# Graph-adjacency aggregation of projected node features, residual add and layer norm

A Trainium2 kernel in raw Bass, and a series of changes to it. Each change is traced through the code, then its result is given.

For each of eight batches the kernel projects sixteen 128-row tiles of `x` with both halves of the weights, then aggregates the projected rows with the adjacency matrix, adds the residual and normalises each row. The first two tiles are projected with plain fp32 matmuls from staged weights; later tiles use a split into top and rest, with a `main_ps` product, a `cross_ps` product and an algebraically exact recombination on the vector engine. During batch 0 the adjacency arrives in 64 chunks, which the scalar engine casts to int8 and the vector engine sums into `deg_part` so that the tensor engine can form the degrees. Every engine has its own instruction block, loops over the same batches, and is ordered against the others only by counting semaphores. Buffers such as `x_raw`, `x_hi`, `x_df` and `agg_ps` come in pairs, and the staged weights and first tiles borrow buffers that get their own use later.

## The reference

~~~python
import numpy as np
import jax
import jax.numpy as jnp
def _softmax(x, axis=-1):
    return jax.nn.softmax(x, axis=axis)
def _gelu(x):
    return jax.nn.gelu(x, approximate=True)
def _silu(x):
    return jax.nn.silu(x)
def _sigmoid(x):
    return jax.nn.sigmoid(x)
def _layernorm(x, axis=-1, eps=1e-5):
    m = jnp.mean(x, axis=axis, keepdims=True)
    v = jnp.var(x, axis=axis, keepdims=True)
    return (x - m) / jnp.sqrt(v + eps)
def _scatter_add(tgt, idx, src, axis=0):
    return tgt.at[idx].add(src)
def _segment_sum(src, seg, n):
    return jax.ops.segment_sum(src, seg, n)
kernel_name = 'mk_adj_resnorm_d1_adj_512_8852c8'
def setup_inputs(seed: int = 0):
    np.random.seed(seed)
    _w = jnp.asarray
    def _rec_inputs():
        import jax
        import jax.numpy as jnp
        _gk = jax.random.key(seed)
        x = -0.000929 + 1 * jax.random.normal(jax.random.fold_in(_gk, 1), (8, 2048, 512), jnp.float32)
        _a = jax.random.bernoulli(jax.random.fold_in(_gk, 2), 0.0078125, (2048, 2048))
        adj = _a.astype(jnp.int32)
        return x, adj
    x, adj = _rec_inputs()
    def _L0_gnn_setup():
        import jax, jax.numpy as jnp
        import numpy as np
        B, K, DIN, DOUT = (32, 64, 512, 512)
        key = jax.random.key(seed)
        k1, k2, k3, k4 = jax.random.split(key, 4)
        x = jax.random.normal(k1, (B, K, DIN), dtype=jnp.float32)
        adj = jax.random.randint(k2, (K, K), 0, 2, dtype=jnp.int32)
        W = jax.random.normal(k3, (DOUT, 2 * DIN), dtype=jnp.float32) * 0.02
        b = jax.random.normal(k4, (DOUT,), dtype=jnp.float32) * 0.02
        return {'x': x, 'adj': adj, 'W': W, 'b': b}
    _L0_gnn_all = _L0_gnn_setup()
    _L0_gnn_in = {k: v for k, v in _L0_gnn_all.items() if k in ('W', 'b', )}
    del _L0_gnn_all
    return {
        "x": x,
        "adj": adj,
        "L0_gnn_W": _L0_gnn_in["W"],
        "L0_gnn_b": _L0_gnn_in["b"],
    }
def reference(x, adj, L0_gnn_W, L0_gnn_b):
    import jax
    import jax.numpy as jnp
    def _L0_gnn_ref(x, adj, W, b):
        import jax, jax.numpy as jnp
        import numpy as np
        B, K, DIN, DOUT = (32, 64, 512, 512)
        Din = x.shape[-1]
        Wi, Wj = (W[:, :Din], W[:, Din:])
        mi = jnp.einsum('bkd,od->bko', x, Wi)
        mj = jnp.einsum('bkd,od->bko', x, Wj)
        a = adj.astype(x.dtype)
        deg = a.sum(axis=1)
        out = deg[None, :, None] * (mi + b) + jnp.einsum('ij,bjo->bio', a, mj)
        return out
    x = _layernorm(x + _L0_gnn_ref(x, adj, L0_gnn_W, L0_gnn_b), axis=-1)
    return x
_drawn_inputs = setup_inputs
def setup_inputs(seed=0):
    import zlib
    import numpy as np
    out = dict(_drawn_inputs(seed))
    spreads = {}
    factors = {}
    for name, (base, spread) in spreads.items():
        noise = np.random.default_rng([zlib.crc32(name.encode()), seed]).standard_normal(out[name].shape)
        drawn = base * np.exp(spread * noise) if base else spread * noise
        out[name] = jnp.asarray(drawn.astype(out[name].dtype))
    for name, factor in factors.items():
        out[name] = (out[name] * factor).astype(out[name].dtype)
    return out
~~~

## The kernel

This version passes the check below.

~~~python
import concourse.bass as bass
from concourse import mybir
from contextlib import ExitStack
def bass_adj_resnorm(nc, x, xt, adjt, wt, b, out):
    fp32 = mybir.dt.float32
    fp32r = mybir.dt.float32r
    bf16 = mybir.dt.bfloat16
    i32 = mybir.dt.int32
    u32 = mybir.dt.uint32
    i8 = mybir.dt.int8
    ALU = mybir.AluOpType
    ACT = mybir.ActivationFunctionType
    AX = mybir.AxisListType
    NB, N, D = x.shape
    DO = wt.shape[2]
    P = 128
    NT = N // P
    DK = D // P
    IB = N // DO
    TPB = DO // P
    GT = 4
    AB = 4
    NG = NT // GT
    NP = NT // 2
    TILES = NB * NT
    WARM_UP = 28
    NATIVE = 2
    LN = 7
    EPS = 1e-5
    HI_BITS = 0xFFFFF000
    S = 4096.0
    x_tiles = x.rearrange("b (t p) d -> (b t) p d", p=P)
    out_tiles = out.rearrange("b (t p) d -> (b t) p d", p=P)
    ctx = ExitStack()
    with ctx:
        def sb(name, shape, dt):
            return ctx.enter_context(nc.sbuf_tensor(name, shape, dt))
        def pb(name):
            return ctx.enter_context(nc.psum_tensor(name, [P, 512], fp32))
        def sem(name):
            return ctx.enter_context(nc.semaphore(name))
        mi_dram = nc.dram_tensor("mi_dram", [TILES, P, DO], fp32, kind="Internal").ap()
        adjT8 = sb("adjT8", [P, NT, N], i8)
        adjT = [sb(f"adjT{s}", [P, NT, P], fp32r) for s in range(2)]
        mj_hi = sb("mj_hi", [P, NT, DO], fp32r)
        mj_lo = sb("mj_lo", [P, NT, DO], fp32r)
        W_hi = sb("W_hi", [P, 2 * DK, DO], fp32r)
        W_lo = sb("W_lo", [P, 2 * DK, DO], fp32r)
        W_df = sb("W_df", [P, 2 * DK, DO], fp32r)
        x_raw = [sb(f"x_raw{s}", [P, D], fp32) for s in range(2)]
        x_top = sb("x_top", [P, D], fp32)
        x_hi = [sb(f"x_hi{s}", [P, D], fp32r) for s in range(2)]
        x_lo = [sb(f"x_lo{s}", [P, D], fp32r) for s in range(2)]
        x_df = [sb(f"x_df{s}", [P, D], fp32r) for s in range(2)]
        cross = [sb(f"cross{h}", [P, DO], fp32) for h in range(2)]
        mj = sb("mj", [P, DO], fp32)
        mi = sb("mi", [P, DO], fp32)
        mi_in = [sb(f"mi_in{s}", [P, DO], fp32) for s in range(2)]
        r = [sb(f"r{s}", [P, D], fp32) for s in range(GT)]
        adj_in = [sb(f"adj_in{s}", [P, DO], i32) for s in range(AB)]
        deg_part = [sb(f"deg_part{s}", [P, DO], fp32r) for s in range(2)]
        bias = sb("bias", [P, DO], fp32)
        deg = sb("deg", [P, NT], fp32)
        ones = sb("ones", [P, 2], fp32r)
        warm = sb("warm", [P, P], bf16)
        stats = sb("stats", [P, 6], fp32)
        mean_var = sb("mean_var", [P, 2], fp32)
        var_eps = sb("var_eps", [P, 1], fp32)
        std = sb("std", [P, 1], fp32)
        inv0 = sb("inv0", [P, 1], fp32)
        newton = sb("newton", [P, 2], fp32)
        inv_std = sb("inv_std", [P, 1], fp32)
        main_ps = [pb(f"main_ps{h}") for h in range(2)]
        cross_ps = [pb(f"cross_ps{h}") for h in range(2)]
        agg_ps = [pb(f"agg_ps{s}") for s in range(2)]
        deg_ps = pb("deg_ps")
        w_stage = [r[0], r[1], r[2], r[3], mi_in[0], mi_in[1], x_top, mi]
        scratch = [adjT8[:, 2 * q:2 * q + 2, N // 2:N].bitcast(fp32) for q in range(NT // 2)]
        w_top = scratch
        x_first = [adj_in[2][:, :].bitcast(fp32), adj_in[3][:, :].bitcast(fp32)]
        def halves(ap):
            return ap.rearrange("p (a d) -> p a d", a=2)
        w_loaded = [sem(f"w_loaded{c}") for c in range(2 * DK)]
        w_top_ready = sem("w_top_ready")
        w_hi_ready = sem("w_hi_ready")
        w_lo_ready = sem("w_lo_ready")
        w_ready = sem("w_ready")
        x_first_loaded = [sem(f"x_first_loaded{s}") for s in range(NATIVE)]
        b_loaded = sem("b_loaded")
        x_loaded = [sem(f"x_loaded{s}") for s in range(2)]
        x_top_ready = sem("x_top_ready")
        x_rest_ready = sem("x_rest_ready")
        x_parts_ready = sem("x_parts_ready")
        x_df_ready = sem("x_df_ready")
        cross_done = sem("cross_done")
        cross_ready = sem("cross_ready")
        main_done = sem("main_done")
        mj_ready = sem("mj_ready")
        mj_hi_ready = sem("mj_hi_ready")
        mj_lo_ready = sem("mj_lo_ready")
        mi_ready = sem("mi_ready")
        mi_stored = sem("mi_stored")
        mi_loaded = [sem(f"mi_loaded{s}") for s in range(2)]
        r_loaded = [sem(f"r_loaded{s}") for s in range(GT)]
        adj_loaded = [sem(f"adj_loaded{s}") for s in range(AB)]
        adj_cast = sem("adj_cast")
        deg_part_ready = sem("deg_part_ready")
        deg_in_psum = sem("deg_in_psum")
        deg_ready = sem("deg_ready")
        adjT_ready = sem("adjT_ready")
        zeroed = sem("zeroed")
        mib_ready = sem("mib_ready")
        res_ready = sem("res_ready")
        agg_done = sem("agg_done")
        sum_ready = sem("sum_ready")
        ln_step = sem("ln_step")
        std_ready = sem("std_ready")
        norm_ready = sem("norm_ready")
        out_stored = [sem(f"out_stored{s}") for s in range(GT)]
        block = ctx.enter_context(nc.Block())
        CHUNKS = IB * NT
        PROJ_CHUNKS = [0, 0, 2, 2, 2, 2, 2, 2, 2, 2, 2, 2, 2, 2, 2, 2]
        AGG_CHUNKS = [4, 3, 3, 3, 3, 4, 4, 4, 4, 4, 0, 0, 0, 0, 0, 0]
        def proj_chunks(t):
            first = sum(PROJ_CHUNKS[:t])
            return range(first, first + PROJ_CHUNKS[t])
        def agg_chunks(i):
            first = sum(PROJ_CHUNKS) + sum(AGG_CHUNKS[:i])
            return range(first, first + AGG_CHUNKS[i])
        def over_batches(eng, batch):
            batch(0)
            with eng.Fori(1, NB - 1) as bt:
                batch(bt)
            batch(NB - 1)
        def over_groups(eng, zero, final, group):
            if zero:
                for g in range(NG):
                    group(g)
            elif final:
                with eng.Fori(0, NG - 1) as g:
                    group(g)
                group(NG - 1)
            else:
                with eng.Fori(0, NG) as g:
                    group(g)
        def known(*v):
            return all(isinstance(a, int) for a in v)
        @block.sync
        def _(sp):
            def load_chunk(c):
                if c >= AB:
                    sp.wait_ge(adj_cast, c - AB + 1)
                    sp.wait_ge(deg_part_ready, c - AB + 1)
                sp.dma_start(adj_in[c % AB][:, :], adjt[c // NT, c % NT]).then_inc(adj_loaded[c % AB], 16)
            def store_mi(n):
                sp.wait_ge(mi_ready, n + 1)
                sp.dma_start(mi_dram[n], mi[:, :]).then_inc(mi_stored, 16)
            sp.dma_start(x_first[0], xt[0]).then_inc(x_first_loaded[0], 16)
            for c in range(DK, 2 * DK):
                sp.dma_start(w_stage[c][:, :], wt[c]).then_inc(w_loaded[c], 16)
            sp.dma_start(x_first[1], xt[1]).then_inc(x_first_loaded[1], 16)
            for c in range(DK):
                sp.dma_start(w_stage[c][:, :], wt[c]).then_inc(w_loaded[c], 16)
            for s in range(2):
                sp.dma_start(x_raw[s][:, :], xt[NATIVE + s]).then_inc(x_loaded[s], 16)
            sp.dma_start(bias[:, :], b.partition_broadcast(P)).then_inc(b_loaded, 16)
            for c in range(2):
                load_chunk(c)
            for n in range(NATIVE):
                sp.wait_ge(main_done, NATIVE + n + 1)
                load_chunk(2 + n)
                store_mi(n)
            def load_mi(m, u):
                sp.dma_start(mi_in[u % 2][:, :], mi_dram[m]).then_inc(mi_loaded[u % 2], 16)
            def load_r(m, u):
                sp.dma_start(r[u][:, :], x_tiles[m]).then_inc(r_loaded[u], 16)
            def batch(bt):
                zero = known(bt) and bt == 0
                base = NT * bt
                def proj(g):
                    for u in range(GT):
                        if zero and GT * g + u < NATIVE:
                            continue
                        if zero:
                            for c in proj_chunks(GT * g + u):
                                load_chunk(c + AB)
                        store_mi(base + GT * g + u)
                over_groups(sp, zero, False, proj)
                sp.wait_ge(mi_stored, 16 * (base + 2))
                for u in range(2):
                    load_mi(base + u, u)
                for u in range(GT - 1):
                    if not zero:
                        sp.wait_ge(out_stored[u], 16 * NG * bt)
                    load_r(base + u, u)
                def agg(g):
                    for u in range(GT):
                        i = GT * g + u
                        m = base + i
                        begin = known(g) and g == 0
                        ending = known(g) and g == NG - 1
                        if begin and u == 0:
                            sp.wait_ge(mi_stored, 16 * (base + NT))
                        if not (ending and u >= GT - 2):
                            sp.wait_ge(res_ready, m + 1)
                            load_mi(m + 2, u)
                        if not (ending and u >= 1):
                            if not (zero and begin and u == 0):
                                sp.wait_ge(out_stored[(u + 3) % GT], 16 * (NG * bt + g + (u + 3) // GT))
                            load_r(m + 3, (u + 3) % GT)
                        if zero:
                            for c in agg_chunks(i):
                                if c + AB < CHUNKS:
                                    load_chunk(c + AB)
                        sp.wait_ge(norm_ready, m + 1)
                        sp.dma_start(out_tiles[m], r[u][:, :]).then_inc(out_stored[u], 16)
                agg(0)
                if zero:
                    for g in range(1, NG - 1):
                        agg(g)
                else:
                    with sp.Fori(1, NG - 1) as g:
                        agg(g)
                agg(NG - 1)
            over_batches(sp, batch)
            for u in range(GT):
                sp.wait_ge(out_stored[u], 16 * NG * NB)
        @block.gpsimd
        def _(pool):
            pool.memset(warm[:, :], 0.0).then_inc(zeroed, 1)
            pool.memset(ones[:, :].bitcast(fp32), 1.0).then_inc(zeroed, 1)
            def add_bias(m, u, turn):
                pool.wait_ge(mi_loaded[u % 2], turn)
                pool.tensor_tensor(mi_in[u % 2][:, :], mi_in[u % 2][:, :], bias[:, :], ALU.add).then_inc(mib_ready, 1)
            def batch(bt):
                zero = known(bt) and bt == 0
                if zero:
                    pool.wait_ge(b_loaded, 16)
                with pool.Fori(0, NP) as k:
                    for u in range(2):
                        add_bias(NT * bt + 2 * k + u, u, 16 * (NP * bt + k + 1))
            over_batches(pool, batch)
        @block.tensor
        def _(pe):
            def project_native(n, h):
                into = main_ps[h] if n == 0 else cross_ps[h]
                if h == 0:
                    pe.wait_ge(x_first_loaded[n], 16)
                for k in range(DK):
                    c = (1 - h) * DK + k
                    if n == 0:
                        pe.wait_ge(w_loaded[c], 16)
                    last = nc.tensor.matmul(into[:, :], x_first[n][:, k * P:(k + 1) * P], w_stage[c][:, :],
                                            start=(k == 0), stop=(k == DK - 1))
                last.then_inc(main_done, 1)
            def project(n, s, h, first):
                half = 1 - h
                if first:
                    pe.wait_ge(w_ready, (h + 1) * DK)
                if h == 0:
                    pe.wait_ge(x_df_ready, n - NATIVE + 1)
                if first:
                    pe.wait_ge(mj_ready if h == 0 else mi_ready, NATIVE)
                else:
                    pe.wait_ge(cross_ready, 2 * (n - NATIVE) - 1 + h)
                for k in range(DK):
                    last = nc.tensor.matmul(cross_ps[h][:, :], x_df[s][:, k * P:(k + 1) * P],
                                            W_df[:, half * DK + k, :], start=(k == 0), stop=(k == DK - 1))
                last.then_inc(cross_done, 1)
                if first:
                    pe.wait_ge(w_hi_ready, (h + 1) * DK)
                    pe.wait_ge(w_lo_ready, (h + 1) * DK)
                if h == 0:
                    pe.wait_ge(x_parts_ready, 2 * (n - NATIVE) + 2)
                pe.wait_ge(mj_ready if h == 0 else mi_ready, n)
                for k in range(DK):
                    nc.tensor.matmul(main_ps[h][:, :], x_hi[s][:, k * P:(k + 1) * P],
                                     W_hi[:, half * DK + k, :], start=(k == 0), stop=False)
                    last = nc.tensor.matmul(main_ps[h][:, :], x_lo[s][:, k * P:(k + 1) * P],
                                            W_lo[:, half * DK + k, :], start=False, stop=(k == DK - 1))
                last.then_inc(main_done, 1)
            def degrees(q):
                pe.wait_ge(deg_part_ready, NT * (q + 1))
                for t in range(TPB):
                    last = nc.tensor.matmul(deg_ps[:, 2 * t:2 * t + 2], deg_part[q % 2][:, t * P:(t + 1) * P], ones[:, :],
                                            start=True, stop=True)
                last.then_inc(deg_in_psum, 1)
            def aggregate(bt, i, s, first, wait_free):
                m = NT * bt + i
                if wait_free:
                    pe.wait_ge(sum_ready, m - 1)
                pe.wait_ge(adjT_ready, m + 1)
                if first:
                    pe.wait_ge(mj_lo_ready, NT * bt + NT - 1 - NATIVE)
                for j in range(NT):
                    if first and j == NT - 1:
                        pe.wait_ge(mj_lo_ready, NT * bt + NT - NATIVE)
                    for part in (mj_hi, mj_lo):
                        last = nc.tensor.matmul(agg_ps[s][:, :], adjT[s][:, j, :], part[:, j, :],
                                                start=(j == 0 and part is mj_hi),
                                                stop=(j == NT - 1 and part is mj_lo))
                last.then_inc(agg_done, 1)
            def batch(bt):
                zero = known(bt) and bt == 0
                final = known(bt) and bt == NB - 1
                def proj(g):
                    for u in range(GT):
                        if zero and GT * g + u < NATIVE:
                            continue
                        n = NT * bt + GT * g + u
                        for h in range(2):
                            project(n, u % 2, h, zero and GT * g + u == NATIVE)
                            if zero and g == 2 and u == 3 and h == 0:
                                degrees(0)
                over_groups(pe, zero, False, proj)
                if zero:
                    for i in range(NT):
                        if i == 2:
                            degrees(1)
                        if i == 7:
                            degrees(2)
                        if i == 11:
                            degrees(3)
                        aggregate(0, i, i % 2, i == 0, i >= 2)
                else:
                    for i in range(2):
                        aggregate(bt, i, i, i == 0, True)
                    with pe.Fori(1, NP) as k:
                        for i in range(2):
                            aggregate(bt, 2 * k + i, i, False, True)
            pe.wait_ge(zeroed, 2)
            with pe.Fori(0, WARM_UP // 4) as _:
                for _ in range(4):
                    nc.tensor.matmul(agg_ps[0][:, 0:P], warm[:, :], warm[:, :], start=True, stop=True)
            for h in range(2):
                for n in range(NATIVE):
                    project_native(n, h)
            over_batches(pe, batch)
        @block.scalar
        def _(act):
            def copy_w_hi(c, order):
                act.wait_ge(w_top_ready, order + 1)
                nc.scalar.activation(halves(W_hi[:, c, :]), w_top[order], ACT.Copy).then_inc(w_hi_ready, 1)
            def native_mj_hi(n):
                act.wait_ge(main_done, n + 1)
                nc.scalar.activation(mj_hi[:, n, :], (main_ps if n == 0 else cross_ps)[0][:, :],
                                     ACT.Copy).then_inc(mj_hi_ready, 1)
            def native_mi(n):
                act.wait_ge(main_done, NATIVE + n + 1)
                if n:
                    act.wait_ge(mi_stored, 16 * n)
                nc.scalar.activation(mi[:, :], (main_ps if n == 0 else cross_ps)[1][:, :],
                                     ACT.Copy).then_inc(mi_ready, 1)
            def parts(n, s):
                act.wait_ge(x_top_ready, n - NATIVE + 1)
                if not (known(n) and n < NATIVE + 2):
                    act.wait_ge(main_done, 2 * n - 2)
                nc.scalar.activation(x_hi[s][:, :], x_top[:, :], ACT.Copy).then_inc(x_parts_ready, 1)
                act.wait_ge(x_rest_ready, n - NATIVE + 1)
                nc.scalar.activation(x_lo[s][:, :], x_raw[s][:, :], ACT.Copy, scale=S).then_inc(x_parts_ready, 1)
            def load_x(n, s):
                act.wait_ge(x_parts_ready, 2 * (n - NATIVE) - 2)
                act.wait_ge(x_df_ready, n - NATIVE - 1)
                act.dma_start(x_raw[s][:, :], xt[n]).then_inc(x_loaded[s], 16)
            def take_cross(n, h):
                act.wait_ge(cross_done, 2 * (n - NATIVE) + 1 + h)
                act.wait_ge(mj_ready if h == 0 else mi_ready, n)
                nc.scalar.activation(cross[h][:, :], cross_ps[h][:, :], ACT.Copy).then_inc(cross_ready, 1)
            def top_of_mj(n, t):
                act.wait_ge(mj_ready, n + 1)
                nc.scalar.activation(mj_hi[:, bass.ds(t, 1), :].rearrange("p t d -> p (t d)"), mj[:, :],
                                     ACT.Copy).then_inc(mj_hi_ready, 1)
            def cast_chunk(c):
                s = c % AB
                act.wait_ge(adj_loaded[s], 16 * (c // AB + 1))
                q, j = c // NT, c % NT
                nc.scalar.activation(adjT8[:, j, q * DO:(q + 1) * DO], adj_in[s][:, :], ACT.Copy).then_inc(adj_cast, 1)
            def widen(i, s, chunks):
                if chunks is not None:
                    act.wait_ge(adj_cast, chunks)
                nc.scalar.activation(adjT[s][:, :, :], adjT8[:, :, bass.ds(i * P, P)], ACT.Copy).then_inc(adjT_ready, 1)
            def root(m):
                act.wait_ge(ln_step, LN * m + 3)
                nc.scalar.activation(std[:, :], var_eps[:, :], ACT.Sqrt).then_inc(std_ready, 1)
            for order in range(DK):
                copy_w_hi(DK + order, order)
            native_mj_hi(0)
            copy_w_hi(0, DK)
            native_mj_hi(1)
            parts(NATIVE, 0)
            load_x(NATIVE + 2, 0)
            native_mi(0)
            for order in range(1, DK):
                copy_w_hi(order, DK + order)
            native_mi(1)
            def batch(bt):
                zero = known(bt) and bt == 0
                final = known(bt) and bt == NB - 1
                def proj(g):
                    last_group = known(g) and g == NG - 1
                    for u in range(GT):
                        t = GT * g + u
                        n = NT * bt + t
                        if zero and t < NATIVE:
                            continue
                        if not (final and last_group and u == GT - 1):
                            parts(n + 1, (u + 1) % 2)
                        take_cross(n, 0)
                        if not (final and last_group and u >= GT - 3):
                            load_x(n + 3, (u + 1) % 2)
                        if zero:
                            for c in proj_chunks(t)[:-1]:
                                cast_chunk(c)
                        take_cross(n, 1)
                        top_of_mj(n, t)
                        if zero:
                            cast_chunk(proj_chunks(t)[-1])
                        if last_group and u in (0, 2):
                            widen(u // 2, u // 2, NT if zero else None)
                over_groups(act, zero, True, proj)
                if zero:
                    for i in range(NT):
                        for c in agg_chunks(i):
                            cast_chunk(c)
                        if i < NT - 2:
                            act.wait_ge(agg_done, i + 1)
                            widen(i + 2, i % 2, NT * ((i + 2) // TPB + 1))
                        root(i)
                else:
                    with act.Fori(0, NP - 1) as k:
                        for i in range(2):
                            m = NT * bt + 2 * k + i
                            act.wait_ge(agg_done, m + 1)
                            widen(2 * k + i + 2, i, None)
                            root(m)
                    for i in range(2):
                        root(NT * bt + NT - 2 + i)
            over_batches(act, batch)
        @block.vector
        def _(dve):
            def split_w(c, order):
                top = w_top[order]
                dve.wait_ge(w_loaded[c], 16)
                nc.vector.tensor_scalar(top.bitcast(u32), halves(w_stage[c][:, :]).bitcast(u32),
                                        HI_BITS, None, ALU.bitwise_and).then_inc(w_top_ready, 1)
                dve.wait_ge(w_top_ready, order + 1)
                nc.vector.tensor_tensor(halves(W_lo[:, c, :]), halves(w_stage[c][:, :]), top,
                                        ALU.subtract).then_inc(w_lo_ready, 1)
                dve.wait_ge(w_lo_ready, order + 1)
                nc.vector.scalar_tensor_tensor(halves(W_df[:, c, :]), top, 1.0 / S,
                                               halves(W_lo[:, c, :]).bitcast(fp32),
                                               ALU.mult, ALU.subtract).then_inc(w_ready, 1)
            def native_mj_lo(n):
                dve.wait_ge(main_done, n + 1)
                dve.wait_ge(mj_hi_ready, n + 1)
                nc.vector.tensor_tensor(mj_lo[:, n, :], (main_ps if n == 0 else cross_ps)[0][:, :],
                                        mj_hi[:, n, :].bitcast(fp32), ALU.subtract).then_inc(mj_ready, 1)
            def split_x(n, s, turn):
                dve.wait_ge(x_loaded[s], turn)
                if not (known(n) and n == NATIVE):
                    dve.wait_ge(x_parts_ready, 2 * (n - NATIVE))
                    dve.wait_ge(x_df_ready, n - NATIVE)
                nc.vector.tensor_scalar(x_top[:, :].bitcast(u32), x_raw[s][:, :].bitcast(u32),
                                        HI_BITS, None, ALU.bitwise_and).then_inc(x_top_ready, 1)
                dve.wait_ge(x_top_ready, n - NATIVE + 1)
                nc.vector.tensor_tensor(x_raw[s][:, :], x_raw[s][:, :], x_top[:, :],
                                        ALU.subtract).then_inc(x_rest_ready, 1)
                dve.wait_ge(x_rest_ready, n - NATIVE + 1)
                if not (known(n) and n < NATIVE + 2):
                    dve.wait_ge(cross_done, 2 * (n - NATIVE) - 2)
                nc.vector.scalar_tensor_tensor(x_df[s][:, :], x_raw[s][:, :], -S, x_top[:, :],
                                               ALU.mult, ALU.add).then_inc(x_df_ready, 1)
            def rest_of_mj(n, t):
                dve.wait_ge(mj_hi_ready, n + 1)
                nc.vector.tensor_tensor(mj_lo[:, bass.ds(t, 1), :].rearrange("p t d -> p (t d)"), mj[:, :],
                                        mj_hi[:, bass.ds(t, 1), :].rearrange("p t d -> p (t d)").bitcast(fp32),
                                        ALU.subtract).then_inc(mj_lo_ready, 1)
            def combine_mj(n):
                dve.wait_ge(main_done, 2 * n + 1)
                dve.wait_ge(cross_ready, 2 * (n - NATIVE) + 1)
                if not (known(n) and n == NATIVE):
                    dve.wait_ge(mj_lo_ready, n - NATIVE)
                nc.vector.scalar_tensor_tensor(mj[:, :], main_ps[0][:, :], 1.0 + 1.0 / S, cross[0][:, :],
                                               ALU.mult, ALU.subtract).then_inc(mj_ready, 1)
            def combine_mi(n):
                dve.wait_ge(main_done, 2 * n + 2)
                dve.wait_ge(cross_ready, 2 * (n - NATIVE) + 2)
                dve.wait_ge(mi_stored, 16 * n)
                nc.vector.scalar_tensor_tensor(mi[:, :], main_ps[1][:, :], 1.0 + 1.0 / S, cross[1][:, :],
                                               ALU.mult, ALU.subtract).then_inc(mi_ready, 1)
            def count_chunk(c):
                s = c % AB
                dve.wait_ge(adj_loaded[s], 16 * (c // AB + 1))
                q = c // NT
                part = deg_part[q % 2]
                if c % NT == 0:
                    if q >= 2:
                        dve.wait_ge(deg_in_psum, q - 1)
                    nc.vector.tensor_copy(part[:, :], adj_in[s][:, :]).then_inc(deg_part_ready, 1)
                else:
                    dve.wait_ge(deg_part_ready, c)
                    nc.vector.tensor_tensor(part[:, :], part[:, :].bitcast(fp32), adj_in[s][:, :],
                                            ALU.add).then_inc(deg_part_ready, 1)
            def take_degrees(q):
                dve.wait_ge(deg_in_psum, q + 1)
                nc.vector.tensor_copy(deg[:, q * TPB:(q + 1) * TPB],
                                      deg_ps[:, 0:2 * TPB].rearrange("p (t c) -> p t c", c=2)[:, :, 0]
                                      ).then_inc(deg_ready, 1)
            def residual(m, i, u, turn):
                dve.wait_ge(mib_ready, m + 1)
                dve.wait_ge(r_loaded[u], turn)
                if known(m) and m < NT:
                    dve.wait_ge(deg_ready, m // TPB + 1)
                nc.vector.scalar_tensor_tensor(r[u][:, :], mi_in[u % 2][:, :], deg[:, bass.ds(i, 1)], r[u][:, :],
                                               ALU.mult, ALU.add).then_inc(res_ready, 1)
            def normalise(m, u, s):
                dve.wait_ge(res_ready, m + 1)
                dve.wait_ge(agg_done, m + 1)
                nc.vector.tensor_tensor(r[u][:, :], agg_ps[s][:, :], r[u][:, :], ALU.add).then_inc(sum_ready, 1)
                dve.drain()
                nc.vector.bn_stats(stats[:, :], r[u][:, :]).then_inc(ln_step, 1)
                dve.drain()
                nc.vector.bn_aggr(mean_var[:, :], stats[:, :]).then_inc(ln_step, 1)
                dve.wait_ge(ln_step, LN * m + 2)
                nc.vector.tensor_scalar_add(var_eps[:, :], mean_var[:, 1:2], EPS).then_inc(ln_step, 1)
                dve.wait_ge(std_ready, m + 1)
                nc.vector.reciprocal(inv0[:, :], std[:, :]).then_inc(ln_step, 1)
                dve.wait_ge(ln_step, LN * m + 4)
                nc.vector.scalar_tensor_tensor(newton[:, 0:1], inv0[:, :], var_eps[:, :], inv0[:, :],
                                               ALU.mult, ALU.mult).then_inc(ln_step, 1)
                dve.wait_ge(ln_step, LN * m + 5)
                nc.vector.tensor_scalar(newton[:, 1:2], newton[:, 0:1], -0.5, 1.5,
                                        ALU.mult, ALU.add).then_inc(ln_step, 1)
                dve.wait_ge(ln_step, LN * m + 6)
                nc.vector.tensor_tensor(inv_std[:, :], inv0[:, :], newton[:, 1:2], ALU.mult).then_inc(ln_step, 1)
                dve.wait_ge(ln_step, LN * m + 7)
                nc.vector.tensor_scalar(r[u][:, :], r[u][:, :], mean_var[:, 0:1], inv_std[:, :],
                                        ALU.subtract, ALU.mult).then_inc(norm_ready, 1)
            for order in range(DK):
                split_w(DK + order, order)
            native_mj_lo(0)
            split_w(0, DK)
            native_mj_lo(1)
            split_x(NATIVE, 0, 16)
            for order in range(1, DK):
                split_w(order, DK + order)
            split_x(NATIVE + 1, 1, 16)
            def batch(bt):
                zero = known(bt) and bt == 0
                final = known(bt) and bt == NB - 1
                def proj(g):
                    for u in range(GT):
                        t = GT * g + u
                        n = NT * bt + t
                        if zero and t < NATIVE:
                            continue
                        combine_mj(n)
                        if not (final and known(g) and g == NG - 1 and u >= GT - 2):
                            split_x(n + 2, u % 2, 16 * (NP * bt + 2 * g + u // 2 + 1))
                        rest_of_mj(n, t)
                        if zero:
                            for c in proj_chunks(t)[:-1]:
                                count_chunk(c)
                        combine_mi(n)
                        if zero:
                            count_chunk(proj_chunks(t)[-1])
                        if zero and g == 3 and u == 1:
                            take_degrees(0)
                over_groups(dve, zero, final, proj)
                base = NT * bt
                residual(base, 0, 0, 16 * (NG * bt + 1))
                def agg(g):
                    for u in range(GT):
                        i = GT * g + u
                        m = base + i
                        if zero:
                            for c in agg_chunks(i):
                                count_chunk(c)
                            if i == 2:
                                take_degrees(1)
                            if i == 7:
                                take_degrees(2)
                            if i == 11:
                                take_degrees(3)
                        ending = known(g) and g == NG - 1 and u == GT - 1
                        if not ending:
                            residual(m + 1, i + 1, (u + 1) % GT, 16 * (NG * bt + g + 1 + (u + 1) // GT))
                        normalise(m, u, u % 2)
                if zero:
                    for g in range(NG):
                        agg(g)
                else:
                    with dve.Fori(0, NG - 1) as g:
                        agg(g)
                    agg(NG - 1)
            over_batches(dve, batch)
def kernel(**inputs):
    import numpy as _np
    import concourse.bacc as _bacc
    from concourse import mybir as _mybir
    from concourse.bass_utils import run_bass_kernel_spmd as _run
    x = _np.asarray(inputs["x"])
    adj = _np.asarray(inputs["adj"])
    w = _np.asarray(inputs["L0_gnn_W"])
    nb, n, d = x.shape
    do = w.shape[0]
    p = 128
    laid = {
        "x": x,
        "xt": x.reshape(nb * n // p, p, d // p, p).transpose(0, 3, 2, 1).reshape(nb * n // p, p, d),
        "adjt": adj.reshape(n // do, do, n // p, p).transpose(0, 2, 3, 1),
        "wt": w.reshape(do, 2 * d // p, p).transpose(1, 2, 0),
        "b": _np.asarray(inputs["L0_gnn_b"]),
    }
    nc = _bacc.Bacc("TRN2", target_bir_lowering=False, num_devices=1, dynamic_dma_scratch_size=4096)
    arrays, args = {}, []
    for name in ("x", "xt", "adjt", "wt", "b"):
        a = _np.ascontiguousarray(laid[name])
        arrays[f"in_{name}"] = a
        args.append(nc.dram_tensor(f"in_{name}", a.shape, _mybir.dt.from_np(a.dtype), kind="ExternalInput").ap())
    args.append(nc.dram_tensor("out_0", x.shape, _mybir.dt.float32, kind="ExternalOutput").ap())
    bass_adj_resnorm(nc, *args)
    r = _run(nc, [arrays], core_ids=[0])
    return r.results[0]["out_0"]
~~~

## The check

Each version is built for the chip and then run in the instruction-level simulator with its race detector on. The run must end, and the outputs must be finite and agree with the reference within bounds. A version can fail by a data race (a PSUM bank conflict among them), a semaphore race, a deadlock, NaN or inf, wrong values, a read of memory that it has not written, or a refusal by the build. The simulator fills memory that was never written with NaN and refuses most reads of bytes that still belong to an earlier tile.

## Change 1, to the kernel above

~~~diff
--- before.py
+++ after.py
@@ -229,11 +229,31 @@
         def _(pool):
             pool.memset(warm[:, :], 0.0).then_inc(zeroed, 1)
             pool.memset(ones[:, :].bitcast(fp32), 1.0).then_inc(zeroed, 1)
+            def difference(n, s):
+                pool.wait_ge(x_parts_ready, 2 * (n - NATIVE) + 2)
+                pool.tensor_tensor(x_df[s][:, :], x_top[:, :], x_lo[s][:, :].bitcast(fp32),
+                                   ALU.subtract).then_inc(x_df_ready, 1)
+            def rest_of_mj(n, t):
+                pool.wait_ge(mj_hi_ready, n + 1)
+                pool.tensor_tensor(mj_lo[:, bass.ds(t, 1), :].rearrange("p t d -> p (t d)"), mj[:, :],
+                                   mj_hi[:, bass.ds(t, 1), :].rearrange("p t d -> p (t d)").bitcast(fp32),
+                                   ALU.subtract).then_inc(mj_lo_ready, 1)
             def add_bias(m, u, turn):
                 pool.wait_ge(mi_loaded[u % 2], turn)
                 pool.tensor_tensor(mi_in[u % 2][:, :], mi_in[u % 2][:, :], bias[:, :], ALU.add).then_inc(mib_ready, 1)
+            difference(NATIVE, 0)
             def batch(bt):
                 zero = known(bt) and bt == 0
+                final = known(bt) and bt == NB - 1
+                def proj(g):
+                    for u in range(GT):
+                        if zero and GT * g + u < NATIVE:
+                            continue
+                        n = NT * bt + GT * g + u
+                        if not (final and known(g) and g == NG - 1 and u == GT - 1):
+                            difference(n + 1, (u + 1) % 2)
+                        rest_of_mj(n, GT * g + u)
+                over_groups(pool, zero, final, proj)
                 if zero:
                     pool.wait_ge(b_loaded, 16)
                 with pool.Fori(0, NP) as k:
@@ -270,8 +290,6 @@
                 if first:
                     pe.wait_ge(w_hi_ready, (h + 1) * DK)
                     pe.wait_ge(w_lo_ready, (h + 1) * DK)
-                if h == 0:
-                    pe.wait_ge(x_parts_ready, 2 * (n - NATIVE) + 2)
                 pe.wait_ge(mj_ready if h == 0 else mi_ready, n)
                 for k in range(DK):
                     nc.tensor.matmul(main_ps[h][:, :], x_hi[s][:, k * P:(k + 1) * P],
@@ -360,7 +378,6 @@
                 nc.scalar.activation(x_lo[s][:, :], x_raw[s][:, :], ACT.Copy, scale=S).then_inc(x_parts_ready, 1)
             def load_x(n, s):
                 act.wait_ge(x_parts_ready, 2 * (n - NATIVE) - 2)
-                act.wait_ge(x_df_ready, n - NATIVE - 1)
                 act.dma_start(x_raw[s][:, :], xt[n]).then_inc(x_loaded[s], 16)
             def take_cross(n, h):
                 act.wait_ge(cross_done, 2 * (n - NATIVE) + 1 + h)
@@ -465,16 +482,6 @@
                 dve.wait_ge(x_top_ready, n - NATIVE + 1)
                 nc.vector.tensor_tensor(x_raw[s][:, :], x_raw[s][:, :], x_top[:, :],
                                         ALU.subtract).then_inc(x_rest_ready, 1)
-                dve.wait_ge(x_rest_ready, n - NATIVE + 1)
-                if not (known(n) and n < NATIVE + 2):
-                    dve.wait_ge(cross_done, 2 * (n - NATIVE) - 2)
-                nc.vector.scalar_tensor_tensor(x_df[s][:, :], x_raw[s][:, :], -S, x_top[:, :],
-                                               ALU.mult, ALU.add).then_inc(x_df_ready, 1)
-            def rest_of_mj(n, t):
-                dve.wait_ge(mj_hi_ready, n + 1)
-                nc.vector.tensor_tensor(mj_lo[:, bass.ds(t, 1), :].rearrange("p t d -> p (t d)"), mj[:, :],
-                                        mj_hi[:, bass.ds(t, 1), :].rearrange("p t d -> p (t d)").bitcast(fp32),
-                                        ALU.subtract).then_inc(mj_lo_ready, 1)
             def combine_mj(n):
                 dve.wait_ge(main_done, 2 * n + 1)
                 dve.wait_ge(cross_ready, 2 * (n - NATIVE) + 1)
@@ -557,7 +564,6 @@
                         combine_mj(n)
                         if not (final and known(g) and g == NG - 1 and u >= GT - 2):
                             split_x(n + 2, u % 2, 16 * (NP * bt + 2 * g + u // 2 + 1))
-                        rest_of_mj(n, t)
                         if zero:
                             for c in proj_chunks(t)[:-1]:
                                 count_chunk(c)
~~~

The change moves the `x_df` write and `rest_of_mj` from the vector block to the gpsimd block, forms `x_df` from `x_lo`, and drops several waits. Two things are to be checked: whether each write of `x_df[s]` in `difference` follows the last `cross_ps` matmul that reads its previous contents, and whether `x_df_ready` orders the matmuls' reads of `x_hi` and `x_lo` after `parts`.

`difference(n, s)` writes `x_df[s]` behind `pool.wait_ge(x_parts_ready, 2 * (n - NATIVE) + 2)`, so both activations of `parts(n, s)` are complete. From tile 4 on, `parts` starts behind `act.wait_ge(main_done, 2 * n - 2)`. `project_native` gives 4 increments and each projected tile 2, so that count is the end of the `main_ps[1]` group of tile `n - 2`. Matmuls complete in program order, and that group follows both `cross_ps` groups which read the old `x_df[s]`. Tiles 2 and 3 are the first contents of the two buffers. The write is ordered.

`project` keeps `pe.wait_ge(x_df_ready, n - NATIVE + 1)` at `h == 0`. `difference(NATIVE, 0)` gives the first increment and `difference(n + 1, (u + 1) % 2)` the rest, 126 in all for tiles 2 to 127. The increment awaited comes from an instruction that waited for both parts of tile `n`, so the reads of `x_hi` and `x_lo` follow them.

`load_x` is covered too: the last reader of `x_raw[s]` is now the `x_lo` activation, which `x_parts_ready` counts.

Verdict: it passes the check.

Result: the version passed the check.

## Change 2, to the kernel above

~~~diff
--- before.py
+++ after.py
@@ -315,7 +315,7 @@
                 over_groups(pe, zero, False, proj)
                 if zero:
                     for i in range(NT):
-                        if i == 2:
+                        if i == 3:
                             degrees(1)
                         if i == 7:
                             degrees(2)
@@ -360,7 +360,6 @@
                 nc.scalar.activation(x_lo[s][:, :], x_raw[s][:, :], ACT.Copy, scale=S).then_inc(x_parts_ready, 1)
             def load_x(n, s):
                 act.wait_ge(x_parts_ready, 2 * (n - NATIVE) - 2)
-                act.wait_ge(x_df_ready, n - NATIVE - 1)
                 act.dma_start(x_raw[s][:, :], xt[n]).then_inc(x_loaded[s], 16)
             def take_cross(n, h):
                 act.wait_ge(cross_done, 2 * (n - NATIVE) + 1 + h)
@@ -382,6 +381,7 @@
             def root(m):
                 act.wait_ge(ln_step, LN * m + 3)
                 nc.scalar.activation(std[:, :], var_eps[:, :], ACT.Sqrt).then_inc(std_ready, 1)
+            act.dma_start(w_stage[DK][:, :], wt[DK]).then_inc(w_loaded[DK], 16)
             for order in range(DK):
                 copy_w_hi(DK + order, order)
             native_mj_hi(0)
~~~

The change moves `degrees(1)` to `i == 3`, drops the `x_df_ready` wait in `load_x`, and issues a load of `wt[DK]` from the scalar queue. Two things are to be checked: whether the reads of `x_raw[s]` for `x_df` finish before `load_x` overwrites it, and whether `w_loaded[DK]` at 16 means `w_stage[DK]` is complete and no longer being written.

In `split_x` the write of `x_df[s]` reads `x_raw[s]` behind `x_rest_ready`, and the `x_lo` activation in `parts` waits for the same count. `load_x` now waits only for `x_parts_ready`, which the two activations raise, so the vector read can still be running. That is a fault, yet its first instance, `load_x(NATIVE + 2, 0)`, stands behind five `copy_w_hi` calls on the scalar queue.

`w_stage[DK]` is `mi_in[0]`. SP's loop `for c in range(DK, 2 * DK)` loads `wt[4]` into it, and the new line, the first of the scalar engine's stream, loads the same chunk. Neither waits for anything, so two DMAs on two queues write the same bytes unordered, before any `load_x` is issued.

`w_loaded[4]` now ends at 32 while `split_w` and `project_native` wait for 16. By the Trainium skill's page "DMA: Bandwidth & Descriptors", each of 16 engines adds 1 when its share lands. Eight engines finishing twice also make 16, with half the chunk absent and a write still in flight.

Verdict: it fails with a data race.

Result: the version failed with a data race.

~~~text
RaceCondition: Single-core race (core 0)
WRITE(mi_in0) without proper synchronization with prior op WRITE(mi_in0) that updates w_loaded4 to 16, but this WRITE only waited on w_loaded4 >= 0. Both are SDMA packets (numbered per (queue, engine) ring, over the whole run, in the order their producers registered them): prior is packets on HWDGE queue of Activation (qActDynamicHW) engines 0,1,2,3,4,5,6,7,8,9,10,11,12,13,14,15 (#0 on engine 0); current is packets on HWDGE queue of SP (qSPDynamicHW) engines 0,1,2,3,4,5,6,7,8,9,10,11,12,13,14,15 (#1 on engine 0): different DMA queues, and nothing but a waited semaphore orders packets across qu [cut]
[cut]
~~~

## Change 3, on top of change 1

~~~diff
--- before.py
+++ after.py
@@ -58,10 +58,10 @@
         mi_in = [sb(f"mi_in{s}", [P, DO], fp32) for s in range(2)]
         r = [sb(f"r{s}", [P, D], fp32) for s in range(GT)]
         adj_in = [sb(f"adj_in{s}", [P, DO], i32) for s in range(AB)]
-        deg_part = [sb(f"deg_part{s}", [P, DO], fp32r) for s in range(2)]
+        deg_part = sb("deg_part", [P, DO], fp32)
         bias = sb("bias", [P, DO], fp32)
         deg = sb("deg", [P, NT], fp32)
-        ones = sb("ones", [P, 2], fp32r)
+        ones = sb("ones", [P, 2], fp32)
         warm = sb("warm", [P, P], bf16)
         stats = sb("stats", [P, 6], fp32)
         mean_var = sb("mean_var", [P, 2], fp32)
@@ -74,7 +74,7 @@
         cross_ps = [pb(f"cross_ps{h}") for h in range(2)]
         agg_ps = [pb(f"agg_ps{s}") for s in range(2)]
         deg_ps = pb("deg_ps")
-        w_stage = [r[0], r[1], r[2], r[3], mi_in[0], mi_in[1], x_top, mi]
+        w_stage = [r[0], r[1], r[2], r[3], mi_in[0], mi_in[1], deg_part, mi]
         scratch = [adjT8[:, 2 * q:2 * q + 2, N // 2:N].bitcast(fp32) for q in range(NT // 2)]
         w_top = scratch
         x_first = [adj_in[2][:, :].bitcast(fp32), adj_in[3][:, :].bitcast(fp32)]
@@ -119,8 +119,8 @@
         out_stored = [sem(f"out_stored{s}") for s in range(GT)]
         block = ctx.enter_context(nc.Block())
         CHUNKS = IB * NT
-        PROJ_CHUNKS = [0, 0, 2, 2, 2, 2, 2, 2, 2, 2, 2, 2, 2, 2, 2, 2]
-        AGG_CHUNKS = [4, 3, 3, 3, 3, 4, 4, 4, 4, 4, 0, 0, 0, 0, 0, 0]
+        PROJ_CHUNKS = [0, 0, 3, 3, 3, 3, 2, 2, 2, 2, 2, 2, 2, 2, 2, 2]
+        AGG_CHUNKS = [0, 3, 3, 3, 3, 2, 2, 4, 4, 4, 4, 0, 0, 0, 0, 0]
         def proj_chunks(t):
             first = sum(PROJ_CHUNKS[:t])
             return range(first, first + PROJ_CHUNKS[t])
@@ -228,7 +228,7 @@
         @block.gpsimd
         def _(pool):
             pool.memset(warm[:, :], 0.0).then_inc(zeroed, 1)
-            pool.memset(ones[:, :].bitcast(fp32), 1.0).then_inc(zeroed, 1)
+            pool.memset(ones[:, :], 1.0).then_inc(zeroed, 1)
             def difference(n, s):
                 pool.wait_ge(x_parts_ready, 2 * (n - NATIVE) + 2)
                 pool.tensor_tensor(x_df[s][:, :], x_top[:, :], x_lo[s][:, :].bitcast(fp32),
@@ -300,7 +300,7 @@
             def degrees(q):
                 pe.wait_ge(deg_part_ready, NT * (q + 1))
                 for t in range(TPB):
-                    last = nc.tensor.matmul(deg_ps[:, 2 * t:2 * t + 2], deg_part[q % 2][:, t * P:(t + 1) * P], ones[:, :],
+                    last = nc.tensor.matmul(deg_ps[:, 2 * t:2 * t + 2], deg_part[:, t * P:(t + 1) * P], ones[:, :],
                                             start=True, stop=True)
                 last.then_inc(deg_in_psum, 1)
             def aggregate(bt, i, s, first, wait_free):
@@ -328,12 +328,12 @@
                         n = NT * bt + GT * g + u
                         for h in range(2):
                             project(n, u % 2, h, zero and GT * g + u == NATIVE)
-                            if zero and g == 2 and u == 3 and h == 0:
+                            if zero and g == 2 and u == 0 and h == 0:
                                 degrees(0)
                 over_groups(pe, zero, False, proj)
                 if zero:
                     for i in range(NT):
-                        if i == 2:
+                        if i == 1:
                             degrees(1)
                         if i == 7:
                             degrees(2)
@@ -498,15 +498,15 @@
             def count_chunk(c):
                 s = c % AB
                 dve.wait_ge(adj_loaded[s], 16 * (c // AB + 1))
-                q = c // NT
-                part = deg_part[q % 2]
+                if c == 0:
+                    dve.wait_ge(main_done, NATIVE)
                 if c % NT == 0:
-                    if q >= 2:
-                        dve.wait_ge(deg_in_psum, q - 1)
-                    nc.vector.tensor_copy(part[:, :], adj_in[s][:, :]).then_inc(deg_part_ready, 1)
+                    if c:
+                        dve.wait_ge(deg_in_psum, c // NT)
+                    nc.vector.tensor_copy(deg_part[:, :], adj_in[s][:, :]).then_inc(deg_part_ready, 1)
                 else:
                     dve.wait_ge(deg_part_ready, c)
-                    nc.vector.tensor_tensor(part[:, :], part[:, :].bitcast(fp32), adj_in[s][:, :],
+                    nc.vector.tensor_tensor(deg_part[:, :], deg_part[:, :], adj_in[s][:, :],
                                             ALU.add).then_inc(deg_part_ready, 1)
             def take_degrees(q):
                 dve.wait_ge(deg_in_psum, q + 1)
~~~

The change makes `deg_part` one fp32 buffer that also stages a weight chunk in place of `x_top`, and reschedules the chunks and two `degrees` calls. Two things are to be checked: whether `count_chunk(0)` writes `deg_part` only after all readers of the staged weights, and whether each `deg_in_psum` wait in `count_chunk` can be met before the tensor engine needs later vector work.

`deg_part` is `w_stage[6]`, one of the chunks 4 to 7 used at `h == 0`. Its readers are `project_native(0, 0)`, `project_native(1, 0)` and `split_w(6, 2)`. The tensor engine runs both tiles at `h == 0` first, so `dve.wait_ge(main_done, NATIVE)` in `count_chunk(0)` covers both. `split_w(6, 2)` passes `dve.wait_ge(w_lo_ready, order + 1)` after its subtract, its last read of the chunk, earlier in the vector stream. The first copy overwrites dead data.

`PROJ_CHUNKS` sums to 32, so chunk 16 falls at tile 8, chunk 32 at `i == 1` and chunk 48 at `i == 7`. `degrees(0)` follows `project` of tile 8 at `h == 0`, which needs `mj_ready` 8, that is `combine_mj(7)`; count 16 is complete at tile 7.

`degrees(1)` stands behind `aggregate` for `i == 0` only, which needs tile 15's `mj_lo`; count 32 is complete at tile 15. `degrees(2)` stands behind `i == 6`, which needs `sum_ready` 5, and count 48 is complete at `i == 6`. Each wait depends only on earlier vector work.

Verdict: it passes the check.

Result: the version passed the check.

## Change 4, on top of change 3

~~~diff
--- before.py
+++ after.py
@@ -328,7 +328,7 @@
                         n = NT * bt + GT * g + u
                         for h in range(2):
                             project(n, u % 2, h, zero and GT * g + u == NATIVE)
-                            if zero and g == 2 and u == 0 and h == 0:
+                            if zero and g == 2 and u == 3 and h == 0:
                                 degrees(0)
                 over_groups(pe, zero, False, proj)
                 if zero:
~~~

The change moves the `degrees(0)` call in the first batch's projection from `u == 0` to `u == 3` of group 2. Two things are to be checked: whether `deg_part` holds exactly the first `NT` chunks when `degrees(0)` reads it, and whether the tensor engine can reach `degrees(0)` without vector work that follows the `deg_in_psum` wait in `count_chunk(16)`.

`degrees(0)` waits for `deg_part_ready` 16, and `count_chunk(16)` copies over `deg_part` only after `dve.wait_ge(deg_in_psum, c // NT)`, here 1. Whenever `degrees(0)` runs, `deg_part` holds chunks 0 to 15 and nothing else, so its contents are right.

`PROJ_CHUNKS` gives tiles 2 to 5 three chunks and tiles 6 and 7 two, so chunk 16 belongs to tile 8. There the vector engine runs `combine_mj(8)`, `split_x(10)`, `count_chunk(16)` and only then `combine_mi(8)`. `degrees(0)` now stands behind `project` of tile 11 at `h == 0`.

On its way the tensor engine passes tile 8 and tile 9 at `h == 0`, which needs `mj_ready` 9 from `combine_mj(8)`. Tile 9 at `h == 1` then needs `mi_ready` 9 before its `main_ps[1]` group. The native tiles gave 2 and `combine_mi` of tiles 2 to 7 gave 6, so the count stands at 8. The ninth is `combine_mi(8)`, behind `count_chunk(16)`, behind `deg_in_psum` still at 0, behind `degrees(0)`, behind this very matmul group. The circle is closed.

Verdict: it deadlocks.

Result: the version deadlocked.

~~~text
DeadlockException: Deadlock detected!
simulate(): machine quiescent with 37 timeline(s) still parked — deadlock:
  core 0 I-137: parked on SemWait { wait: SyncWait { sync_type: semaphore, id: 140, ant_name: Some("deg_part_ready"), wait_mode: sem_ge_imm, wait_value: Some(17), wait_reg: None }, receive_overhead_ns: 0 }
  core 0 I-1453: parked on DeviceAcquire { device: Engine { engine: PE, component: WAIT_STAGE }, role: OTHER, parts: DeviceParts { mask: 65535, mode: 0 } }
  core 0 I-1453: parked on SemWait { wait: SyncWait { sync_type: semaphore, id: 127, ant_name: Some("mi_ready"), wait_mode: sem_ge_imm, wait_value: Some(9), wait_reg: None }, receive_overhead_ns: 29 }
  core 0 I-1454: parked on DeviceAcquire { device: Engine { engine: PE, component: WAIT_STAGE }, role: OTHER, parts: DeviceParts { mask: 65535, mode: 0 } }
[cut]
~~~

## Change 5, to the kernel above

~~~diff
--- before.py
+++ after.py
@@ -270,8 +270,6 @@
                 if first:
                     pe.wait_ge(w_hi_ready, (h + 1) * DK)
                     pe.wait_ge(w_lo_ready, (h + 1) * DK)
-                if h == 0:
-                    pe.wait_ge(x_parts_ready, 2 * (n - NATIVE) + 2)
                 pe.wait_ge(mj_ready if h == 0 else mi_ready, n)
                 for k in range(DK):
                     nc.tensor.matmul(main_ps[h][:, :], x_hi[s][:, k * P:(k + 1) * P],
~~~

The change removes the tensor engine's wait on `x_parts_ready` ahead of the `main_ps` matmuls in `project`. Two things are to be checked: whether the first projected tile's reads of `x_hi[0]` and `x_lo[0]` are ordered after `parts(NATIVE, 0)`, and whether for later tiles the `cross_ready` wait orders those reads after `parts(n, s)` through the scalar engine's program order.

`parts(NATIVE, 0)` writes `x_hi[0]` and then `x_lo[0]` on the scalar engine, directly after `native_mj_hi(1)`. For tile 2 at `h == 0` the tensor engine now waits for `w_ready` 4, `x_df_ready` 1, `mj_ready` 2, `w_hi_ready` 4 and `w_lo_ready` 4. `w_ready`, `w_lo_ready` and `x_df_ready` are raised by the vector engine, and its `x_df` write waits for `x_rest_ready` alone. `w_hi_ready` 4 is the fourth `copy_w_hi`. `mj_ready` 2 is `native_mj_lo(1)`, which waited for `native_mj_hi(1)`. The chain ends one activation short of the write of `x_hi[0]`, so the first `main_ps[0]` matmul can read that buffer while it is being filled. This is a data race.

From tile 3 on, `h == 0` waits for `cross_ready` `2 * (n - NATIVE) - 1`, the increment of `take_cross(n - 1, 0)`. The scalar stream has `parts(n, s)` ahead of that call, and the Trainium skill's page "PSUM — Partial Sum Buffer" calls the queue a strict FIFO. Those tiles are ordered; tile 2 takes the `first` branch and has no such wait.

Verdict: it fails with a data race.

Result: the version failed with a data race.

~~~text
RaceCondition: Single-core race (core 0)
READ(x_hi0) without proper synchronization with prior op WRITE(x_hi0) which is Activation instruction #8, but this READ is only synchronized with Activation instructions through #7.
Prior Instruction I-2603 : ACT Activation wait:S[x_top_ready]>=1 out=[dt.float32r@x_hi0_set:[[512, 128], [1, 512]]] in=[dt.float32@x_top_set:[[512, 128], [1, 512]], 0, 1, 0] func=ActivationFunctionType.Copy  update:S[x_parts_ready]++1
Current Instruction I-977 :  PE Matmult wait:S[mj_ready]>=2 out=[dt.float32@main_ps0_set:[[512, 128], [1, 512]]] in=[dt.float32r@W_hi_set+2048:[[4096, 128], [1, 512]], dt.float32r@x_hi0_set:[[512, 128], [1, 128]]] start_tensor_calc=True stop_tensor_calc=False tile_size=(128, 128) tile_position=(0, 0) 
~~~

## Change 6, to the kernel above

~~~diff
--- before.py
+++ after.py
@@ -360,7 +360,6 @@
                 nc.scalar.activation(x_lo[s][:, :], x_raw[s][:, :], ACT.Copy, scale=S).then_inc(x_parts_ready, 1)
             def load_x(n, s):
                 act.wait_ge(x_parts_ready, 2 * (n - NATIVE) - 2)
-                act.wait_ge(x_df_ready, n - NATIVE - 1)
                 act.dma_start(x_raw[s][:, :], xt[n]).then_inc(x_loaded[s], 16)
             def take_cross(n, h):
                 act.wait_ge(cross_done, 2 * (n - NATIVE) + 1 + h)
~~~

The change removes the wait on `x_df_ready` in `load_x`, leaving the `x_parts_ready` wait ahead of the DMA into `x_raw[s]`. Two things are to be checked: whether the `load_x(NATIVE + 2, 0)` DMA follows every read of tile `NATIVE` in `x_raw[0]`, and whether each `load_x` in the loop follows the vector engine's read of `x_raw[s]` for `x_df`.

`load_x(NATIVE + 2, 0)` fills `x_raw[0]`, which holds tile 2. Three instructions touch that tile after the in-place subtract begins: the subtract itself, the `x_lo` activation in `parts(NATIVE, 0)`, and the vector instruction that writes `x_df[0]` from `x_raw[0]`. The last two both start on `x_rest_ready` 1, on different engines. The remaining wait is `x_parts_ready` `2 * 2 - 2`, so 2, and both increments come from the two activations. It therefore proves the subtract and the `x_lo` read finished, and says nothing of the `x_df` read. The DMA can write tile 4 over bytes the vector engine is still reading: a data race, and tile 2's `x_df` may mix two tiles.

In the loop, `load_x(n + 3, (u + 1) % 2)` replaces tile `n + 1`. Ahead of it stand `parts(n + 1)`, which waits for `x_rest_ready`, and `take_cross(n, 0)`, which waits for tile `n`'s `cross_ps[0]` matmuls and for `combine_mj(n - 1)`. `split_x(n + 1)` comes after `combine_mj(n - 1)` on the vector engine, so neither of them guards its `x_df` read.

Verdict: it fails with a data race.

Result: the version failed with a data race.

~~~text
RaceCondition: Single-core race (core 0)
WRITE(x_raw0) without proper synchronization with prior op READ(x_raw0) which is DVE instruction #20, but this WRITE is only synchronized with DVE instructions through #19. The current op is SDMA packets on HWDGE queue of Activation (qActDynamicHW) engines 0,1,2,3,4,5,6,7,8,9,10,11,12,13,14,15 (#0 on engine 0).
Prior Instruction I-3771 : DVE TensorScalarPtr wait:S[x_rest_ready]>=1 out=[dt.float32r@x_df0_set:[[512, 128], [1, 512]]] in=[dt.float32@x_raw0_set:[[512, 128], [1, 512]], -4096, dt.float32@x_top_set:[[512, 128], [1, 512]]] op0=AluOpType.mult reverse0=False op1=AluOpType.add reverse1=False apply_transpose=False is_tensor_scalar_addr=False is_scalar_tensor_tensor=True is_tensor_tensor_scan=False negate_second_output=False  update:S[x_df_ready]++1
[cut]
~~~

## Change 7, to the kernel above

~~~diff
--- before.py
+++ after.py
@@ -466,8 +466,6 @@
                 nc.vector.tensor_tensor(x_raw[s][:, :], x_raw[s][:, :], x_top[:, :],
                                         ALU.subtract).then_inc(x_rest_ready, 1)
                 dve.wait_ge(x_rest_ready, n - NATIVE + 1)
-                if not (known(n) and n < NATIVE + 2):
-                    dve.wait_ge(cross_done, 2 * (n - NATIVE) - 2)
                 nc.vector.scalar_tensor_tensor(x_df[s][:, :], x_raw[s][:, :], -S, x_top[:, :],
                                                ALU.mult, ALU.add).then_inc(x_df_ready, 1)
             def rest_of_mj(n, t):
~~~

The change removes the `cross_done` wait ahead of the write of `x_df[s]` in `split_x`. Two things are to be checked: whether the `cross_ps[0]` matmuls of tile `n - 2` have read `x_df[s]` before that write, and whether the `cross_ps[1]` matmuls of the same tile have read it before that write.

`split_x(n, s)` runs in the vector engine's pass for tile `n - 2`, directly after `combine_mj(n - 2)`. That call waits for `main_done` `2 * (n - 2) + 1`, the end of the `main_ps[0]` group of tile `n - 2`. The Trainium skill's page "TensorE: Matmul & The Clock Gate" says matmuls complete in program order, and the `cross_ps[0]` group precedes it. The first set of reads of `x_df[s]` is finished.

The `cross_ps[1]` group of tile `n - 2` reads the same `x_df[s]` and comes after that `main_ps[0]` group. The other waits left in `split_x` are `x_loaded`, `x_parts_ready` `2 * (n - NATIVE)`, `x_df_ready` `n - NATIVE`, `x_top_ready` and `x_rest_ready`. The second stands for `parts(n - 1)`, whose own `main_done` wait reaches only tile `n - 3`; the others are the load and vector instructions.

At `n = 4` the vector engine therefore knows only `main_done` 5 of tile 2. It may write tile 4's difference into `x_df[0]` while the `cross_ps[1]` matmuls of tile 2 still read it. This is a data race that can spoil `mi`.

Verdict: it fails with a data race.

Result: the version failed with a data race.

~~~text
RaceCondition: Single-core race (core 0)
WRITE(x_df0) without proper synchronization with prior op READ(x_df0) which is PE instruction #57, but this WRITE is only synchronized with PE instructions through #56.
Prior Instruction I-988 :  PE Matmult wait:S[mi_ready]>=2 out=[dt.float32@cross_ps1_set:[[512, 128], [1, 512]]] in=[dt.float32r@W_df_set:[[4096, 128], [1, 512]], dt.float32r@x_df0_set:[[512, 128], [1, 128]]] start_tensor_calc=True stop_tensor_calc=False tile_size=(128, 128) tile_position=(0, 0) 
[cut]
~~~

## Change 8, to the kernel above

~~~diff
--- before.py
+++ after.py
@@ -116,11 +116,12 @@
         ln_step = sem("ln_step")
         std_ready = sem("std_ready")
         norm_ready = sem("norm_ready")
+        last_stored = sem("last_stored")
         out_stored = [sem(f"out_stored{s}") for s in range(GT)]
         block = ctx.enter_context(nc.Block())
         CHUNKS = IB * NT
         PROJ_CHUNKS = [0, 0, 2, 2, 2, 2, 2, 2, 2, 2, 2, 2, 2, 2, 2, 2]
-        AGG_CHUNKS = [4, 3, 3, 3, 3, 4, 4, 4, 4, 4, 0, 0, 0, 0, 0, 0]
+        AGG_CHUNKS = [2, 3, 3, 3, 3, 3, 3, 4, 4, 4, 4, 0, 0, 0, 0, 0]
         def proj_chunks(t):
             first = sum(PROJ_CHUNKS[:t])
             return range(first, first + PROJ_CHUNKS[t])
~~~

The change declares a semaphore `last_stored` and redistributes the counts in `AGG_CHUNKS`. Two things are to be checked: whether the chunks cast by each `i` satisfy the `adj_cast` threshold of the `widen` that follows on the scalar engine, and whether `count_chunk` brings `deg_part_ready` to each `degrees` threshold without the vector and tensor engines waiting on each other.

`PROJ_CHUNKS` sums to 28, so with the new list the scalar engine has cast 30 chunks after `i == 0`, 36 after `i == 2`, 48 after `i == 6` and 64 after `i == 10`. `widen(i + 2, ...)` asks for `NT * ((i + 2) // TPB + 1)`: 16 at `i` 0 and 1, 32 from `i == 2`, 48 from `i == 6`, 64 from `i == 10`. The casts stand ahead of `widen` in the same pass, so 36, 48 and 64 meet each step.

`degrees(1)` stands ahead of `aggregate` for `i == 2` and needs 32. Chunk 31 is counted at vector `i == 1`, which needs nothing from the tensor engine beyond `agg_done` 1, and the tensor engine reaches `degrees(1)` without any `sum_ready`. `degrees(2)` needs 48, complete at `i == 6`; the preceding `aggregate` needs `sum_ready` 5. `degrees(3)` needs 64, complete at `i == 10`; the preceding one needs `sum_ready` 9.

Chunk 32 waits for `deg_in_psum` 1, from the projection. Chunk 48, at `i == 7`, waits for 2, from `degrees(1)`. Both increments come earlier, so no circle forms.

Verdict: it passes the check.

Result: the version passed the check.
